# A change to a kernel

A Trainium2 kernel in raw Bass. Each change is traced through the code before it is run; then its result is given, and at the end why.

## The inputs

From the reference program:

~~~python
kernel_name = 'mk_seq_postln_d1_jaxref_r2_a62a91'
~~~

The reference program's inputs, by name, type and shape:

~~~text
L0_attn_x: float32 [4, 2048, 512]
L0_attn_fwd_log_real: float32 [128]
L0_attn_fwd_imag: float32 [128]
L0_attn_fwd_B_real: float32 [128, 512]
L0_attn_fwd_B_imag: float32 [128, 512]
L0_attn_fwd_C_real: float32 [512, 128]
L0_attn_fwd_C_imag: float32 [512, 128]
L0_attn_fwd_D: float32 [512]
L0_attn_fwd_log_Delta: float32 [128]
L0_attn_bwd_log_real: float32 [128]
L0_attn_bwd_imag: float32 [128]
L0_attn_bwd_B_real: float32 [128, 512]
L0_attn_bwd_B_imag: float32 [128, 512]
L0_attn_bwd_C_real: float32 [512, 128]
L0_attn_bwd_C_imag: float32 [512, 128]
L0_attn_bwd_D: float32 [512]
L0_attn_bwd_log_Delta: float32 [128]
L0_ffn_weight: float32 [512, 512]
~~~

## The kernel

This version passes the check below. Parts that the changes do not touch are left out, as marked.

~~~python
import concourse.bass as bass
from concourse import mybir
from contextlib import ExitStack
import numpy as np
P = 128
NB, L, H = 4, 2048, 512
T = 512
NK = L // T
HB = H // P
TB = T // P
EPS = 1e-5
LAM_MIN = 1e-6
MAGIC = 12582912.0
TWO_PI = 2 * np.pi
PI_1 = float(np.float32(6.28125))
PI_2 = float(np.float32(TWO_PI - PI_1))
PI_3 = float(np.float32(TWO_PI - PI_1 - PI_2))
PI_DOWN = float(np.nextafter(np.float32(np.pi), np.float32(0)))
F_, B_ = 0, 1
def build(nc, x_d, bt_d, ct_d, wt_d, d_d, par_d, out_d):
    f32, f32r = mybir.dt.float32, mybir.dt.float32r
    ALU = mybir.AluOpType
    ACT = mybir.ActivationFunctionType
    AX = mybir.AxisListType.X
    ctx = ExitStack()
    with ctx:
        def sb(name, shape, dt=f32):
            return ctx.enter_context(nc.sbuf_tensor(name, [P] + shape, dt))
        def sem(name):
            return ctx.enter_context(nc.semaphore(name))
        x_a = sb("x_a", [HB, T])
        x_hi = sb("x_hi", [2, HB, T], f32r)
        x_lo = sb("x_lo", [2, HB, T], f32r)
        x_b = sb("x_b", [HB, T])
        bt_hi = sb("bt_hi", [HB, 4, P], f32r)
        bt_lo = sb("bt_lo", [HB, 4, P], f32r)
        ct = sb("ct", [4, H])
        wc = sb("wc", [HB, H], f32r)
        d_sb = sb("d_sb", [2, HB])
        tab_in = sb("tab_in", [2, 2, T])
        tab_out = sb("tab_out", [2, 2, T])
# ... lines 42 to 46 left out
        prod = sb("prod", [2, 2, T])
# ... lines 48 to 65 left out
        ones = sb("ones", [P])
        small = sb("small", [64])
        minus_half = sb("minus_half", [TB])
        rho = sb("rho", [2])
        scale = sb("scale", [1])
        pu = ctx.enter_context(nc.psum_tensor("pu", [P, 2, 2, T], f32))
        py = ctx.enter_context(nc.psum_tensor("py", [P, 4, T], f32))
        bt_loaded, ct_loaded, wt_loaded, par_loaded = map(sem, (
            "bt_loaded", "ct_loaded", "wt_loaded", "par_loaded"))
        consts_ready, ident_ready = sem("consts_ready"), sem("ident_ready")
        bt_hi_ready, bt_lo_ready = sem("bt_hi_ready"), sem("bt_lo_ready")
        ct_ready = sem("ct_ready")
        exps_ready, decay_ready = sem("exps_ready"), sem("decay_ready")
        exponent_ready = sem("exponent_ready")
        phase_ready, sincos_ready = sem("phase_ready"), sem("sincos_ready")
        abs_sums, mean_abs, thresholds = sem("abs_sums"), sem("mean_abs"), sem("thresholds")
        ternary_ready, row_means, wc_ready = sem("ternary_ready"), sem("row_means"), sem("wc_ready")
        setup_step, pool_step = sem("setup_step"), sem("pool_step")
        xa_loaded = sem("xa_loaded")
        x_hi_ready, x_lo_ready = sem("x_hi_ready"), sem("x_lo_ready")
        u_done = sem("u_done")
# ... lines 87 to 100 left out
        final_ready, stored = sem("final_ready"), sem("stored")
        def first(b):
            return isinstance(b, int) and b == 0
        def last(b):
            return isinstance(b, int) and b == NB
        def chunk_a(b, k):
            return NK * b + k
        def chunk_b(b, k):
            return NK * (b - 1) + k
        def ahead(b, k):
            return last(b) and 0 < k < NK
        def outputs(b, k):
            here = range(HB if ahead(b, k) else 0, 2 * HB)
            return here, range(HB if ahead(b, k + 1) else 0)
        def following(b, k):
            return (b, k + 1) if k < NK - 1 else (b + 1, 0)
        def slot(b, pos):
            return pos + (b % 2) * (NK - 1 - 2 * pos)
        def rotations(b, k):
            if first(b):
                return 3 * k - 1 if k else 0
            begun = 3 * NK + 1 + 4 * NK * (b - 1)
            if last(b):
                return begun + k
            return begun + (4 * k - 1 if k else 0)
        def out_f_done(b, k):
            return rotations(b, k) + (3 if k == NK - 1 else 1 if last(b) or k == 0 else 2)
        def start(eng, *sems):
            for x in sems:
                eng.sem_inc(x, 16 if x is stored else 1)
        def steps(eng, step):
            for k in range(NK):
                step(0, k)
            with eng.Fori(1, NB) as b:
                for k in range(NK):
                    step(b, k)
            for k in range(NK):
                step(NB, k)
        bt_raw = s[:, :, :].rearrange("p h (c q) -> p h c q", c=4)
        wt_raw = w[:, :, :]
        abs_out, ternary = s[:, :, :], x_b[:, :, :]
        th_hi = sb("th_hi", [2], f32r)
        block = ctx.enter_context(nc.Block())
        @block.sync
        def _(sp):
            sp.dma_start(bt_raw, bt_d).then_inc(bt_loaded, 16)
            sp.dma_start(small[:, 0:6], par_d).then_inc(par_loaded, 16)
            def load_a(b, k):
                if not (first(b) and k == 0):
                    sp.wait_ge(x_lo_ready, HB * chunk_a(b, k))
                sp.dma_start(x_a[:, :, :], x_d[bass.ds((NK * b) % (NK * NB) + (NK - 1 - k), 1)]
                             .rearrange("o p h t -> p (o h) t")).then_inc(xa_loaded, 16)
            load_a(0, 0)
            def step(b, k):
                if first(b) and k == 0:
                    sp.dma_start(wt_raw, wt_d).then_inc(wt_loaded, 16)
                    sp.dma_start(ct[:, :, :], ct_d).then_inc(ct_loaded, 16)
                    sp.dma_start(d_sb[:, :, :], d_d).then_inc(ct_loaded, 16)
                if not last(b):
                    load_a(*following(b, k))
                if first(b) and k == NK - 1:
                    sp.wait_ge(wc_ready, HB)
                    sp.dma_start(x_b[:, :, :], x_d[0]).then_inc(xb_loaded, 16)
                if not first(b) and not (last(b) and k == NK - 1):
                    if last(b):
                        sp.wait_ge(y_read, 2 * HB * (chunk_b(b, k) + 1))
                    sp.wait_ge(s_added, 1 + 2 * HB * chunk_b(b, k) + (HB if last(b) else 2 * HB))
                    sp.dma_start(x_b[:, :, :], x_d[bass.ds(chunk_b(b, k) + 1, 1)]
                                 .rearrange("o p h t -> p (o h) t")).then_inc(xb_loaded, 16)
            steps(sp, step)
            sp.wait_ge(stored, 16 + 16 * (NB * NK + 1))
        @block.tensor
        def _(pe):
            start(pe, y_done, ff_done)
            def u_products(b, k, directions=(F_, B_)):
                for d in directions:
                    if not (first(b) and k == 0):
                        pe.wait_ge(rotated, rotations(b, k) - (k == 0 or d == F_))
                    if first(b) and k == 0:
                        pe.wait_ge(bt_hi_ready, 1)
                        pe.wait_ge(bt_lo_ready, 1)
                    for c in range(2):
                        acc = pu[:, d, c, :]
                        for h in range(HB):
                            if d == 0 and c == 0:
                                pe.wait_ge(x_hi_ready, HB * chunk_a(b, k) + h + 1)
                            nc.tensor.matmul(acc, bt_lo[:, h, 2 * d + c, :], x_hi[:, k % 2, h, :],
                                             start=(h == 0), stop=False)
                            nc.tensor.matmul(acc, bt_hi[:, h, 2 * d + c, :], x_hi[:, k % 2, h, :],
                                             start=False, stop=False)
                    for c in range(2):
                        acc = pu[:, d, c, :]
                        for h in range(HB):
                            if d == 0 and c == 0:
                                pe.wait_ge(x_lo_ready, HB * chunk_a(b, k) + h + 1)
                            mm = nc.tensor.matmul(acc, bt_hi[:, h, 2 * d + c, :], x_lo[:, k % 2, h, :],
                                                  start=False, stop=(h == HB - 1))
                    mm.then_inc(u_done, 1)
            def y_products(b, k, directions=(F_, B_)):
                n = chunk_b(b, k)
                for d in directions:
                    if d == F_:
                        pe.wait_ge(rotated, rotations(b, k) - (0 if last(b) and k else 2))
                    elif k == 0:
                        pe.wait_ge(rotated, rotations(b, 0))
                    if d == B_ and ahead(b, k) and k > 1:
                        pe.wait_ge(y_read, 2 * HB * (n - 1) + HB)
                    for h in range(HB):
                        if d == B_ and ahead(b, k):
                            acc = pu[:, h // 2, h % 2, :]
                        else:
                            acc = py[:, h, :]
                            if d == F_ and h < 2:
                                pe.wait_ge(w_ready, 1 + TB * n - 1 + h)
                            elif d == F_:
                                pe.wait_ge(t_squared, 1 + TB * n - 3 + h)
                            else:
                                pe.wait_ge(y_read, 2 * HB * n + h + 1)
                        for c in range(2):
                            states = (st_f[:, c, :] if d == F_ else
                                      st_b[:, bass.ds(slot(b - 1, k), 1), c, :].rearrange("p o t -> p (o t)"))
                            mm = nc.tensor.matmul(acc, ct[:, 2 * d + c, P * h:P * h + P], states,
                                                  start=(c == 0), stop=(c == 1))
                        mm.then_inc(y_done, 1)
            def feed_forward(b, k):
# ... lines 226 to 241 left out
                def low(t):
                    for h in range(HB):
                        if t == 0:
                            pe.wait_ge(s_lo_ready, HB * n + h + 1)
                        mm = nc.tensor.matmul(py[:, t % 2, :], s_lo[:, h, P * t:P * t + P], wc[:, h, :],
                                              start=False, stop=(h == HB - 1))
                    mm.then_inc(ff_done, 1)
                transpose(0)
                pe.wait_ge(s_hi_ready, HB * (n + 1))
                high(0)
                transpose(1)
# ... lines 253 to 259 left out
            def mean_setup():
                pe.wait_ge(abs_sums, 1)
                pe.wait_ge(consts_ready, 1)
                nc.tensor.matmul(py[:, 0, 0:1], ones[:, :], small[:, 40:41], start=True, stop=True)\
                  .then_inc(mean_abs, 1)
            def row_means_setup():
                pe.wait_ge(ternary_ready, 1)
                for h in range(HB):
                    mm = nc.tensor.matmul(py[:, 1, :], ones[:, :], x_b[:, h, :],
                                          start=(h == 0), stop=(h == HB - 1))
                mm.then_inc(row_means, 1)
            def step(b, k):
                if first(b):
                    u_products(b, k)
                elif last(b):
                    y_products(b, k, [F_] if ahead(b, k) else [F_, B_])
                    if ahead(b, k + 1):
                        y_products(b, k + 1, [B_])
                elif k < NK - 1:
                    y_products(b, k)
                    u_products(b, k)
                else:
                    u_products(b, k, [F_])
                    y_products(b, k)
                    u_products(b, k, [B_])
                if not first(b):
                    feed_forward(b, k)
                if first(b) and k == 0:
                    mean_setup()
                if first(b) and k == 2:
                    row_means_setup()
                if first(b) and k == 3:
                    pe.wait_ge(wc_ready, HB)
                    pe.wait_ge(ct_ready, 1)
                    pe.wait_ge(ident_ready, 2)
            steps(pe, step)
        @block.scalar
        def _(act):
            start(act, t_squared, stored)
            act.wait_ge(bt_loaded, 16)
            nc.scalar.activation(bt_hi[:, :, :, :], bt_raw, ACT.Copy).then_inc(bt_hi_ready, 1)
            def weights_setup():
                act.wait_ge(wt_loaded, 16)
                act.wait_ge(bt_lo_ready, 1)
                nc.scalar.activation(abs_out, wt_raw, ACT.Abs, accum_out=small[:, 40:41]).then_inc(abs_sums, 1)
                act.wait_ge(ct_loaded, 32)
                for c in (1, 3):
                    neg = nc.scalar.activation(ct[:, c, :], ct[:, c, :], ACT.Copy, scale=-1.0)
                neg.then_inc(ct_ready, 1)
            def x_high(b, k):
                if not (first(b) and k < 2):
                    act.wait_ge(u_done, 2 * (chunk_a(b, k) - 1))
                act.wait_ge(xa_loaded, 16 * (chunk_a(b, k) + 1))
                for h in range(HB):
                    nc.scalar.activation(x_hi[:, k % 2, h, :], x_a[:, h, :], ACT.Copy).then_inc(x_hi_ready, 1)
            def final(b, k):
                n = chunk_b(b, k)
                act.wait_ge(shift_ready, n + 1)
                halves = 2 if last(b) and k == NK - 1 else 1
                rows = TB // halves
                for i in range(halves):
# ... lines 321 to 324 left out
                    fin.then_inc(final_ready, 1)
                    act.wait_ge(final_ready, n + 1 + i)
                    act.dma_start(out_d[bass.ds(n, 1), P * ts[0]:P * (ts[-1] + 1), :]
                                  .rearrange("o (t p) h -> p (o t) h", p=P), w[:, ts[0]:ts[-1] + 1, :])\
                       .then_inc(stored, 16)
            x_high(0, 0)
            def step(b, k):
                if first(b) and k == 0:
                    act.wait_ge(phase_ready, 1)
                    for d in (F_, B_):
                        nc.scalar.activation(tab_out[:, d, 1, :], prod[:, d, 0, :], ACT.Sin)
                        sc = nc.scalar.activation(tab_out[:, d, 0, :], prod[:, d, 1, :], ACT.Sin, scale=-1.0)
                    sc.then_inc(sincos_ready, 1)
                    weights_setup()
                if not first(b):
                    n = chunk_b(b, k)
                    def s_high(h):
                        act.wait_ge(s_added, 1 + 2 * HB * n + HB + h + 1)
                        nc.scalar.activation(s_hi[:, h, :], s[:, h, :], ACT.Copy).then_inc(s_hi_ready, 1)
                    def gelu(n, j):
                        act.wait_ge(y_read, 2 * HB * n + j + 1)
                        nc.scalar.activation(y[:, j, :], y[:, j, :], ACT.Gelu).then_inc(gelu_ready, 1)
                    here, early = outputs(b, k)
                    for j in here:
                        if k and j == (6 if last(b) else 0 if k == NK - 1 else 2):
                            final(b, k - 1)
                        gelu(n, j)
                        if j >= HB + 2:
                            s_high(j - HB - 2)
                    s_high(HB - 2)
                    s_high(HB - 1)
                if not last(b):
                    x_high(*following(b, k))
                if not first(b):
                    for t in range(TB):
                        act.wait_ge(t_done, TB * n + t + 1)
                        act.wait_ge(w_ready, 1 + TB * n + max(t - 1, 0))
                        bank = py[:, 2 + t % 2, :]
                        nc.scalar.activation(s_t[:, t % 2, :], bank, ACT.Copy,
                                             accum_out=sums[:, 0, t:t + 1]).then_inc(t_copied, 1)
                        act.wait_ge(t_copied, TB * n + t + 1)
                        nc.scalar.activation(bank, bank, ACT.Square,
                                             accum_out=sums[:, 1, t:t + 1]).then_inc(t_squared, 1)
                    for j in early:
                        gelu(n + 1, j)
                    if k == NK - 1:
                        final(b, k)
            steps(act, step)
        @block.gpsimd
        def _(pool):
            start(pool, s_added)
            count = [0]
            def link(ins):
                count[0] += 1
                ins.then_inc(pool_step, 1)
                pool.wait_ge(pool_step, count[0])
            nc.gpsimd.memset(minus_half[:, :], -0.5)
            link(nc.gpsimd.memset(small[:, 44:48], float(np.e)))
            pool.wait_ge(par_loaded, 16)
            nc.gpsimd.tensor_tensor(small[:, 8:12], small[:, 44:48], small[:, 0:4], ALU.pow).then_inc(exps_ready, 1)
            nc.gpsimd.memset(ones[:, :], 1.0 / H).then_inc(consts_ready, 1)
            nc.gpsimd.memset(ident[:, :], 0.0).then_inc(ident_ready, 1)
            pool.wait_ge(ident_ready, 1)
            nc.gpsimd.affine_select(out=ident[:, :], in_=ident[:, :], compare_op=ALU.not_equal, fill=1.0,
                                    base=0, pattern=[[-1, P]], channel_multiplier=1).then_inc(ident_ready, 1)
            pool.wait_ge(exponent_ready, 1)
            nc.gpsimd.tensor_tensor(rho[:, :], small[:, 44:46], small[:, 12:14], ALU.pow).then_inc(decay_ready, 1)
            def ternary_setup():
                pool.wait_ge(thresholds, 1)
                link(nc.gpsimd.tensor_scalar(x_b[:, :, :], wt_raw, small[:, 41:42], None, ALU.is_gt))
                link(nc.gpsimd.tensor_scalar(wt_raw, wt_raw, small[:, 42:43], None, ALU.is_lt))
                nc.gpsimd.tensor_tensor(x_b[:, :, :], x_b[:, :, :], wt_raw, ALU.subtract).then_inc(ternary_ready, 1)
            def x_low(b, k):
                for h in range(HB):
                    pool.wait_ge(x_hi_ready, HB * chunk_a(b, k) + h + 1)
                    nc.gpsimd.tensor_tensor(x_lo[:, k % 2, h, :], x_a[:, h, :], x_hi[:, k % 2, h, :].bitcast(f32),
                                            ALU.subtract)\
                      .then_inc(x_lo_ready, 1)
            def norm_factors(b, k):
                n = chunk_b(b, k)
                pool.wait_ge(var_ready, n + 1)
                nc.gpsimd.tensor_tensor(rstd[:, :], var_e[:, :], minus_half[:, :], ALU.pow).then_inc(rstd_ready, 1)
                pool.wait_ge(rstd_ready, n + 1)
                nc.gpsimd.tensor_tensor(shift[:, :], neg_mean[:, :], rstd[:, :], ALU.mult).then_inc(shift_ready, 1)
            x_low(0, 0)
            def step(b, k):
                if not first(b):
                    here, early = outputs(b, k)
                    if k and not last(b):
                        norm_factors(b, k - 1)
                    n = chunk_b(b, k)
                    def s_low(h):
                        pool.wait_ge(s_hi_ready, HB * n + h + 1)
                        nc.gpsimd.tensor_tensor(s_lo[:, h, :], s[:, h, :], s_hi[:, h, :].bitcast(f32),
                                                ALU.subtract).then_inc(s_lo_ready, 1)
                    def add(n, j):
                        h = j % HB
                        if j == 0:
                            pool.wait_ge(xb_loaded, 16 * (n + 1))
                            pool.wait_ge(ff_done, 1 + TB * n)
                        pool.wait_ge(gelu_ready, 2 * HB * n + j + 1)
                        if j >= HB:
                            pool.wait_ge(s_added, 1 + 2 * HB * n + h + 1)
                        nc.gpsimd.tensor_tensor(s[:, h, :], (x_b if j < HB else s)[:, h, :], y[:, j, :],
                                                ALU.add).then_inc(s_added, 1)
                    for j in here:
                        add(n, j)
                    for h in range(HB):
                        s_low(h)
                if not last(b):
                    x_low(*following(b, k))
                if first(b) and k == 0:
                    ternary_setup()
                if not first(b):
                    for j in early:
                        add(n + 1, j)
                    if k == NK - 1 or last(b):
                        norm_factors(b, k)
            steps(pool, step)
        @block.vector
        def _(dve):
            start(dve, w_ready)
            count = [0]
            def link(ins):
                count[0] += 1
                ins.then_inc(setup_step, 1)
                dve.wait_ge(setup_step, count[0])
            V = nc.vector
            def tables_setup():
# ... lines 454 to 456 left out
                link(V.tensor_copy(jv[:, 1, ::-1], jv[:, 0, :]))
                dve.wait_ge(exps_ready, 1)
                delta, theta = small[:, 10:12], small[:, 14:16]
                link(V.scalar_tensor_tensor(out=small[:, 12:14], in0=small[:, 8:10], scalar=-1.0, in1=delta,
                                            op0=ALU.mult, op1=ALU.mult))
                V.tensor_tensor(theta, small[:, 4:6], delta, ALU.mult).then_inc(exponent_ready, 1)
                dve.wait_ge(exponent_ready, 1)
                turns, th_lo = small[:, 16:18], small[:, 20:22]
                link(V.tensor_scalar(turns, theta, 1 / TWO_PI, MAGIC, ALU.mult, ALU.add))
                link(V.tensor_scalar(turns, turns, MAGIC, None, ALU.subtract))
                for part in (PI_1, PI_2, PI_3):
                    link(V.scalar_tensor_tensor(out=theta, in0=turns, scalar=-part, in1=theta,
                                                op0=ALU.mult, op1=ALU.add))
                link(V.tensor_copy(th_hi[:, :], theta))
                link(V.tensor_tensor(th_lo, theta, th_hi[:, :].bitcast(f32), ALU.subtract))
                for d in (F_, B_):
                    ph, q = prod[:, d, 0, :], prod[:, d, 1, :]
                    link(V.tensor_scalar(ph, jv[:, d, :], th_hi[:, d:d + 1].bitcast(f32), None, ALU.mult))
                    link(V.tensor_scalar(q, jv[:, d, :], theta[:, d:d + 1], 1 / TWO_PI, ALU.mult, ALU.mult))
                    link(V.tensor_scalar(q, q, MAGIC, MAGIC, ALU.add, ALU.subtract))
# ... lines 477 to 479 left out
                                                op0=ALU.mult, op1=ALU.add))
                    link(V.tensor_scalar(ph, ph, PI_DOWN, -PI_DOWN, ALU.min, ALU.max))
                    link(V.scalar_tensor_tensor(out=q, in0=ph, scalar=-1.0, in1=ph, op0=ALU.mult, op1=ALU.max))
                    op = V.tensor_scalar(q, q, float(np.pi / 2), None, ALU.subtract)
                op.then_inc(phase_ready, 1)
                a, b_, m, keep = small[:, 22:24], small[:, 4:6], small[:, 24:26], small[:, 26:28]
                link(V.tensor_tensor(a, small[:, 8:10], small[:, 8:10], ALU.mult))
                link(V.tensor_tensor(m, b_, b_, ALU.mult))
                link(V.tensor_tensor(m, m, a, ALU.add))
                link(V.tensor_scalar(m, m, LAM_MIN ** 2, None, ALU.is_lt))
                link(V.tensor_scalar(keep, m, -1.0, 1.0, ALU.mult, ALU.add))
                link(V.tensor_scalar(m, m, LAM_MIN, None, ALU.mult))
                link(V.scalar_tensor_tensor(out=a, in0=small[:, 8:10], scalar=-1.0, in1=keep,
                                            op0=ALU.mult, op1=ALU.mult))
                link(V.tensor_tensor(a, a, m, ALU.add))
                bb = small[:, 28:30]
                link(V.tensor_tensor(bb, b_, keep, ALU.mult))
                den, t0 = small[:, 30:32], small[:, 32:34]
                link(V.tensor_tensor(den, a, a, ALU.mult))
                link(V.tensor_tensor(t0, bb, bb, ALU.mult))
                link(V.tensor_tensor(den, den, t0, ALU.add))
                link(V.reciprocal(den, den))
                dve.wait_ge(sincos_ready, 1)
                dve.wait_ge(decay_ready, 1)
                lr, li, g = small[:, 34:36], small[:, 36:38], small[:, 48:52]
                for d, j in ((F_, 0), (B_, T - 1)):
                    link(V.tensor_tensor(lr[:, d:d + 1], tab_out[:, d, 0, j:j + 1], rho[:, d:d + 1], ALU.mult))
                    link(V.tensor_tensor(li[:, d:d + 1], tab_out[:, d, 1, j:j + 1], rho[:, d:d + 1], ALU.mult))
                link(V.tensor_scalar(lr, lr, -1.0, None, ALU.add))
                link(V.tensor_tensor(g[:, 0:2], lr, a, ALU.mult))
                link(V.tensor_tensor(t0, li, bb, ALU.mult))
                link(V.tensor_tensor(g[:, 0:2], g[:, 0:2], t0, ALU.add))
                link(V.tensor_tensor(g[:, 2:4], li, a, ALU.mult))
                link(V.tensor_tensor(t0, lr, bb, ALU.mult))
                link(V.tensor_tensor(g[:, 2:4], g[:, 2:4], t0, ALU.subtract))
                link(V.tensor_tensor(g[:, 0:2], g[:, 0:2], den, ALU.mult))
                link(V.tensor_tensor(g[:, 2:4], g[:, 2:4], den, ALU.mult))
                for d in (F_, B_):
                    gr, gi = g[:, d:d + 1], g[:, 2 + d:3 + d]
                    cos, sin = tab_out[:, d, 0, :], tab_out[:, d, 1, :]
                    link(V.tensor_scalar(prod[:, 0, 0, :], sin, gi, None, ALU.mult))
                    link(V.tensor_scalar(prod[:, 0, 1, :], sin, gr, None, ALU.mult))
                    link(V.scalar_tensor_tensor(out=tab_in[:, d, 0, :], in0=cos, scalar=gr, in1=prod[:, 0, 0, :],
                                                op0=ALU.mult, op1=ALU.add))
                    link(V.scalar_tensor_tensor(out=tab_in[:, d, 1, :], in0=cos, scalar=gi, in1=prod[:, 0, 1, :],
                                                op0=ALU.mult, op1=ALU.subtract))
            def ternary_setup():
                dve.wait_ge(mean_abs, 1)
                link(V.tensor_scalar(scale[:, :], py[:, 0, 0:1], 1.0 / H, EPS, ALU.mult, ALU.max))
                link(V.tensor_scalar(small[:, 41:42], scale[:, :], 0.5, None, ALU.mult))
                V.tensor_scalar(small[:, 42:43], scale[:, :], -0.5, None, ALU.mult).then_inc(thresholds, 1)
            def centre_setup():
                dve.wait_ge(row_means, 1)
                for h in range(HB):
                    V.tensor_tensor(wc[:, h, :], x_b[:, h, :], py[:, 1, :], ALU.subtract).then_inc(wc_ready, 1)
            def wide(table):
                return table.to_broadcast([P, 2, T])
            def rotate_in(b, k, d, done):
                n = 2 * chunk_a(b, k) + d
                dve.wait_ge(rotated, done)
                dve.wait_ge(u_done, n + 1)
                V.tensor_tensor(prod[:, 0, :, :], pu[:, d, :, :], wide(tab_in[:, d, 0:1, :]), ALU.mult)
                V.tensor_tensor(pu[:, d, :, :], pu[:, d, :, :], wide(tab_in[:, d, 1:2, :]), ALU.mult)\
                 .then_inc(in_products, 1)
                dve.wait_ge(in_products, n + 1)
                if d == F_:
                    sl = bass.ds(slot(b, NK - 1 - k), 1)
                    re, im = v_f[:, sl, 0, :], v_f[:, sl, 1, :]
                    re, im = (v.rearrange("p o t -> p (o t)") for v in (re, im))
                else:
                    re, im = v_b[:, 0, :], v_b[:, 1, :]
                V.tensor_tensor(re, prod[:, 0, 0, :], pu[:, d, 1, :], ALU.subtract)
                V.tensor_tensor(im, prod[:, 0, 1, :], pu[:, d, 0, :], ALU.add).then_inc(rotated, 1)
            def rotate_out(n, d, re, im, z_ready, products):
                dve.wait_ge(z_ready, n + 1)
# ... lines 555 to 587 left out
            def out_f(b, k):
                n = chunk_b(b, k)
                rotate_out(n, F_, st_f[:, 0, :], st_f[:, 1, :], zf_ready, outf_products)
            def read_y(b, k, j):
                n = chunk_b(b, k)
                half, h = divmod(j, HB)
                d = 1 - half if ahead(b, k) else half
                bank = pu[:, h // 2, h % 2, :] if ahead(b, k) and d == B_ else py[:, h, :]
                if j == 0:
                    dve.wait_ge(xb_loaded, 16 * (n + 1))
                if k:
                    dve.wait_ge(s_added, 1 + 2 * HB * n - (2 * HB - 1 - j))
                elif j == 0:
                    dve.wait_ge(s_added, 1 + 2 * HB * n)
                dve.wait_ge(y_done, 1 + 2 * HB * n + j + 1)
                V.scalar_tensor_tensor(out=y[:, j, :], in0=x_b[:, h, :], scalar=d_sb[:, d, h:h + 1],
                                       in1=bank, op0=ALU.mult, op1=ALU.add).then_inc(y_read, 1)
            def norm(b, k, between=()):
# ... lines 606 to 635 left out
                V.scalar_tensor_tensor(out=var_e[:, :], in0=mean_sq[:, :], scalar=EPS, in1=gap_sq[:, :],
                                       op0=ALU.mult, op1=ALU.add).then_inc(eps_var, 1)
                dve.wait_ge(eps_var, n + 1)
                V.tensor_scalar(var_e[:, :], var_e[:, :], 1 / H, EPS * EPS, ALU.mult, ALU.add).then_inc(var_ready, 1)
            def step(b, k):
                fill = []
                done = rotations(b, k)
                def backward(b, k, done):
                    return [lambda: scan_b(b, k, 0, done), lambda: scan_b(b, k, 1, done), lambda: out_b(b, k)]
                if k and not last(b):
                    fill = backward(b, k - 1, done)
                if not first(b):
                    if not last(b) and k == NK - 1:
                        while fill:
                            fill.pop(0)()
                        fill = [lambda: rotate_in(b, k, F_, out_f_done(b, k) - 2)]
                    here, early = outputs(b, k)
                    for j in here:
                        read_y(b, k, j)
                        if fill:
                            fill.pop(0)()
                while fill:
                    fill.pop(0)()
                if first(b) and k == 1:
                    ternary_setup()
                if first(b) and k == 3:
                    centre_setup()
                def next_forward():
                    nb, nk = (b, k + 1) if k < NK - 1 else (b + 1, 0)
                    before = out_f_done(b, k) - 1
                    scan_f(nb, nk, 0, before)
                    scan_f(nb, nk, 1, before)
                    out_f(nb, nk)
                if not first(b) and k < NK - 1:
                    next_forward()
                if not last(b):
                    if k < NK - 1:
                        done = done + (k > 0) if first(b) else out_f_done(b, k)
                        rotate_in(b, k, F_, done)
                        rotate_in(b, k, B_, done + 1)
                    else:
                        if first(b):
                            rotate_in(b, k, F_, out_f_done(b, k) - 2)
                        next_forward()
                        rotate_in(b, k, B_, out_f_done(b, k))
                        fill = backward(b, k, out_f_done(b, k) + 1)
                        if first(b):
                            for op in fill:
                                op()
                if not first(b):
                    for j in early:
                        read_y(b, k + 1, j)
                    norm(b, k, fill)
            dve.wait_ge(bt_hi_ready, 1)
            V.tensor_tensor(bt_lo[:, :, :, :], bt_raw, bt_hi[:, :, :, :].bitcast(f32), ALU.subtract).then_inc(bt_lo_ready, 1)
            tables_setup()
            steps(dve, step)
def kernel(**inputs):
    import numpy as _np
    import concourse.bacc as _bacc
# ... lines 696 to 710 left out
    args = [nc.dram_tensor(f"{n}_dram", v.shape, _mybir.dt.from_np(v.dtype), kind="ExternalInput").ap()
            for n, v in arrays.items()]
    out = nc.dram_tensor("out_dram", (NB * NK, T, H), _mybir.dt.float32, kind="ExternalOutput").ap()
# ... lines 714 to 717 left out
~~~

## The check

Each version is built for the chip and then run in the instruction-level simulator with its race detector on. The run must end, and the outputs must be finite and agree with the reference within bounds. A version can fail by a data race, a semaphore race, a deadlock, NaN or inf, wrong values, a read of memory that it has not written, or a refusal by the build. The simulator fills memory that was never written with NaN and refuses most reads of bytes that still belong to an earlier tile.

## Change 1, to the kernel above

~~~diff
--- before.py
+++ after.py
@@ -75,7 +75,9 @@
         consts_ready, ident_ready = sem("consts_ready"), sem("ident_ready")
         bt_hi_ready, bt_lo_ready = sem("bt_hi_ready"), sem("bt_lo_ready")
         ct_ready = sem("ct_ready")
-        exps_ready, decay_ready = sem("exps_ready"), sem("decay_ready")
+        exps_ready, decay_ready, theta_ready = sem("exps_ready"), sem("decay_ready"), sem("theta_ready")
+        first_sincos, modulus_ready, inverse_ready = map(sem, ("first_sincos", "modulus_ready", "inverse_ready"))
+        gain_ready, table_products = sem("gain_ready"), sem("table_products")
         exponent_ready = sem("exponent_ready")
         phase_ready, sincos_ready = sem("phase_ready"), sem("sincos_ready")
         abs_sums, mean_abs, thresholds = sem("abs_sums"), sem("mean_abs"), sem("thresholds")
@@ -137,14 +139,18 @@
             for k in range(NK):
                 step(NB, k)
         bt_raw = s[:, :, :].rearrange("p h (c q) -> p h c q", c=4)
-        wt_raw = w[:, :, :]
-        abs_out, ternary = s[:, :, :], x_b[:, :, :]
+        wt_raw = y[:, 0:HB, :]
+        ternary = w[:, :, :]
+        phase = y[:, HB:2 * HB, :].rearrange("p (d c) t -> p d c t", d=2)
         th_hi = sb("th_hi", [2], f32r)
+        lam_re, is_small, keep, lam_im = small[:, 22:24], small[:, 24:26], small[:, 26:28], small[:, 28:30]
+        modulus, temp = small[:, 30:32], small[:, 32:34]
+        lr, li, gain = small[:, 34:36], small[:, 36:38], small[:, 48:52]
         block = ctx.enter_context(nc.Block())
         @block.sync
         def _(sp):
+            sp.dma_start(small[:, 0:6], par_d).then_inc(par_loaded, 16)
             sp.dma_start(bt_raw, bt_d).then_inc(bt_loaded, 16)
-            sp.dma_start(small[:, 0:6], par_d).then_inc(par_loaded, 16)
             def load_a(b, k):
                 if not (first(b) and k == 0):
                     sp.wait_ge(x_lo_ready, HB * chunk_a(b, k))
@@ -159,7 +165,6 @@
                 if not last(b):
                     load_a(*following(b, k))
                 if first(b) and k == NK - 1:
-                    sp.wait_ge(wc_ready, HB)
                     sp.dma_start(x_b[:, :, :], x_d[0]).then_inc(xb_loaded, 16)
                 if not first(b) and not (last(b) and k == NK - 1):
                     if last(b):
@@ -176,24 +181,25 @@
                 for d in directions:
                     if not (first(b) and k == 0):
                         pe.wait_ge(rotated, rotations(b, k) - (k == 0 or d == F_))
-                    if first(b) and k == 0:
+                    if first(b) and k == 0 and d == F_:
                         pe.wait_ge(bt_hi_ready, 1)
-                        pe.wait_ge(bt_lo_ready, 1)
                     for c in range(2):
-                        acc = pu[:, d, c, :]
                         for h in range(HB):
                             if d == 0 and c == 0:
                                 pe.wait_ge(x_hi_ready, HB * chunk_a(b, k) + h + 1)
-                            nc.tensor.matmul(acc, bt_lo[:, h, 2 * d + c, :], x_hi[:, k % 2, h, :],
+                            nc.tensor.matmul(pu[:, d, c, :], bt_hi[:, h, 2 * d + c, :], x_hi[:, k % 2, h, :],
                                              start=(h == 0), stop=False)
-                            nc.tensor.matmul(acc, bt_hi[:, h, 2 * d + c, :], x_hi[:, k % 2, h, :],
+                    if first(b) and k == 0:
+                        pe.wait_ge(bt_lo_ready, d + 1)
+                    for c in range(2):
+                        for h in range(HB):
+                            nc.tensor.matmul(pu[:, d, c, :], bt_lo[:, h, 2 * d + c, :], x_hi[:, k % 2, h, :],
                                              start=False, stop=False)
                     for c in range(2):
-                        acc = pu[:, d, c, :]
                         for h in range(HB):
                             if d == 0 and c == 0:
                                 pe.wait_ge(x_lo_ready, HB * chunk_a(b, k) + h + 1)
-                            mm = nc.tensor.matmul(acc, bt_hi[:, h, 2 * d + c, :], x_lo[:, k % 2, h, :],
+                            mm = nc.tensor.matmul(pu[:, d, c, :], bt_hi[:, h, 2 * d + c, :], x_lo[:, k % 2, h, :],
                                                   start=False, stop=(h == HB - 1))
                     mm.then_inc(u_done, 1)
             def y_products(b, k, directions=(F_, B_)):
@@ -265,7 +271,7 @@
             def row_means_setup():
                 pe.wait_ge(ternary_ready, 1)
                 for h in range(HB):
-                    mm = nc.tensor.matmul(py[:, 1, :], ones[:, :], x_b[:, h, :],
+                    mm = nc.tensor.matmul(py[:, 1, :], ones[:, :], ternary[:, h, :],
                                           start=(h == 0), stop=(h == HB - 1))
                 mm.then_inc(row_means, 1)
             def step(b, k):
@@ -296,12 +302,26 @@
         @block.scalar
         def _(act):
             start(act, t_squared, stored)
+            act.wait_ge(theta_ready, 1)
+            nc.scalar.activation(small[:, 60:62], small[:, 56:58], ACT.Sin)
+            nc.scalar.activation(small[:, 58:60], small[:, 62:64], ACT.Sin, scale=-1.0).then_inc(first_sincos, 1)
             act.wait_ge(bt_loaded, 16)
             nc.scalar.activation(bt_hi[:, :, :, :], bt_raw, ACT.Copy).then_inc(bt_hi_ready, 1)
+            def tables_setup():
+                for d in (F_, B_):
+                    act.wait_ge(phase_ready, d + 1)
+                    nc.scalar.activation(tab_out[:, d, 1, :], phase[:, d, 0, :], ACT.Sin)
+                    nc.scalar.activation(tab_out[:, d, 0, :], phase[:, d, 1, :], ACT.Sin, scale=-1.0)\
+                      .then_inc(sincos_ready, 1)
+                    if d == F_:
+                        act.wait_ge(gain_ready, 1)
+                    act.wait_ge(sincos_ready, d + 1)
+                    nc.scalar.activation(phase[:, d, 0, :], tab_out[:, d, 1, :], ACT.Copy, scale=gain[:, 2 + d:3 + d])
+                    nc.scalar.activation(phase[:, d, 1, :], tab_out[:, d, 1, :], ACT.Copy, scale=gain[:, d:d + 1])\
+                      .then_inc(table_products, 1)
             def weights_setup():
                 act.wait_ge(wt_loaded, 16)
-                act.wait_ge(bt_lo_ready, 1)
-                nc.scalar.activation(abs_out, wt_raw, ACT.Abs, accum_out=small[:, 40:41]).then_inc(abs_sums, 1)
+                nc.scalar.activation(ternary, wt_raw, ACT.Abs, accum_out=small[:, 40:41]).then_inc(abs_sums, 1)
                 act.wait_ge(ct_loaded, 32)
                 for c in (1, 3):
                     neg = nc.scalar.activation(ct[:, c, :], ct[:, c, :], ACT.Copy, scale=-1.0)
@@ -330,12 +350,7 @@
             x_high(0, 0)
             def step(b, k):
                 if first(b) and k == 0:
-                    act.wait_ge(phase_ready, 1)
-                    for d in (F_, B_):
-                        nc.scalar.activation(tab_out[:, d, 1, :], prod[:, d, 0, :], ACT.Sin)
-                        sc = nc.scalar.activation(tab_out[:, d, 0, :], prod[:, d, 1, :], ACT.Sin, scale=-1.0)
-                    sc.then_inc(sincos_ready, 1)
-                    weights_setup()
+                    tables_setup()
                 if not first(b):
                     n = chunk_b(b, k)
                     def s_high(h):
@@ -355,6 +370,8 @@
                     s_high(HB - 1)
                 if not last(b):
                     x_high(*following(b, k))
+                if first(b) and k == 0:
+                    weights_setup()
                 if not first(b):
                     for t in range(TB):
                         act.wait_ge(t_done, TB * n + t + 1)
@@ -387,13 +404,58 @@
             pool.wait_ge(ident_ready, 1)
             nc.gpsimd.affine_select(out=ident[:, :], in_=ident[:, :], compare_op=ALU.not_equal, fill=1.0,
                                     base=0, pattern=[[-1, P]], channel_multiplier=1).then_inc(ident_ready, 1)
+            def tt(out, a, b_, op):
+                link(nc.gpsimd.tensor_tensor(out, a, b_, op))
+            def ts(out, a, s1, s2, op1, op2=None):
+                link(nc.gpsimd.tensor_scalar(out, a, s1, s2, op1, op2) if op2 else
+                     nc.gpsimd.tensor_scalar(out, a, s1, s2, op1))
+            def modulus_setup():
+                pool.wait_ge(exps_ready, 1)
+                tt(lam_re, small[:, 8:10], small[:, 8:10], ALU.mult)
+                tt(is_small, small[:, 4:6], small[:, 4:6], ALU.mult)
+                tt(is_small, is_small, lam_re, ALU.add)
+                ts(is_small, is_small, LAM_MIN ** 2, None, ALU.is_lt)
+                ts(keep, is_small, -1.0, 1.0, ALU.mult, ALU.add)
+                ts(is_small, is_small, LAM_MIN, None, ALU.mult)
+                tt(lam_re, small[:, 8:10], keep, ALU.mult)
+                tt(lam_re, is_small, lam_re, ALU.subtract)
+                tt(lam_im, small[:, 4:6], keep, ALU.mult)
+                tt(modulus, lam_re, lam_re, ALU.mult)
+                tt(temp, lam_im, lam_im, ALU.mult)
+                nc.gpsimd.tensor_tensor(modulus, modulus, temp, ALU.add).then_inc(modulus_ready, 1)
+            def gain_setup():
+                pool.wait_ge(first_sincos, 1)
+                pool.wait_ge(decay_ready, 1)
+                tt(lr, small[:, 58:60], rho[:, :], ALU.mult)
+                tt(li, small[:, 60:62], rho[:, :], ALU.mult)
+                ts(lr, lr, -1.0, None, ALU.add)
+                tt(gain[:, 0:2], lr, lam_re, ALU.mult)
+                tt(temp, li, lam_im, ALU.mult)
+                tt(gain[:, 0:2], gain[:, 0:2], temp, ALU.add)
+                tt(gain[:, 2:4], li, lam_re, ALU.mult)
+                tt(temp, lr, lam_im, ALU.mult)
+                tt(gain[:, 2:4], gain[:, 2:4], temp, ALU.subtract)
+                pool.wait_ge(inverse_ready, 1)
+                nc.gpsimd.tensor_tensor(gain[:, 0:2], gain[:, 0:2], modulus, ALU.mult)
+                nc.gpsimd.tensor_tensor(gain[:, 2:4], gain[:, 2:4], modulus, ALU.mult).then_inc(gain_ready, 1)
+            modulus_setup()
             pool.wait_ge(exponent_ready, 1)
             nc.gpsimd.tensor_tensor(rho[:, :], small[:, 44:46], small[:, 12:14], ALU.pow).then_inc(decay_ready, 1)
+            def weights_low(d):
+                pool.wait_ge(bt_hi_ready, 1)
+                c = slice(2 * d, 2 * d + 2)
+                nc.gpsimd.tensor_tensor(bt_lo[:, :, c, :], bt_raw[:, :, c, :], bt_hi[:, :, c, :].bitcast(f32),
+                                        ALU.subtract).then_inc(bt_lo_ready, 1)
             def ternary_setup():
                 pool.wait_ge(thresholds, 1)
-                link(nc.gpsimd.tensor_scalar(x_b[:, :, :], wt_raw, small[:, 41:42], None, ALU.is_gt))
+                link(nc.gpsimd.tensor_scalar(ternary, wt_raw, small[:, 41:42], None, ALU.is_gt))
                 link(nc.gpsimd.tensor_scalar(wt_raw, wt_raw, small[:, 42:43], None, ALU.is_lt))
-                nc.gpsimd.tensor_tensor(x_b[:, :, :], x_b[:, :, :], wt_raw, ALU.subtract).then_inc(ternary_ready, 1)
+                nc.gpsimd.tensor_tensor(ternary, ternary, wt_raw, ALU.subtract).then_inc(ternary_ready, 1)
+            def centre_setup():
+                pool.wait_ge(row_means, 1)
+                for h in range(HB):
+                    nc.gpsimd.tensor_tensor(wc[:, h, :], ternary[:, h, :], py[:, 1, :], ALU.subtract)\
+                      .then_inc(wc_ready, 1)
             def x_low(b, k):
                 for h in range(HB):
                     pool.wait_ge(x_hi_ready, HB * chunk_a(b, k) + h + 1)
@@ -406,7 +468,10 @@
                 nc.gpsimd.tensor_tensor(rstd[:, :], var_e[:, :], minus_half[:, :], ALU.pow).then_inc(rstd_ready, 1)
                 pool.wait_ge(rstd_ready, n + 1)
                 nc.gpsimd.tensor_tensor(shift[:, :], neg_mean[:, :], rstd[:, :], ALU.mult).then_inc(shift_ready, 1)
+            weights_low(F_)
+            gain_setup()
             x_low(0, 0)
+            weights_low(B_)
             def step(b, k):
                 if not first(b):
                     here, early = outputs(b, k)
@@ -431,9 +496,11 @@
                         add(n, j)
                     for h in range(HB):
                         s_low(h)
+                if first(b) and k == NK - 1:
+                    centre_setup()
                 if not last(b):
                     x_low(*following(b, k))
-                if first(b) and k == 0:
+                if first(b) and k == 1:
                     ternary_setup()
                 if not first(b):
                     for j in early:
@@ -467,10 +534,15 @@
                 for part in (PI_1, PI_2, PI_3):
                     link(V.scalar_tensor_tensor(out=theta, in0=turns, scalar=-part, in1=theta,
                                                 op0=ALU.mult, op1=ALU.add))
+                first_sin, first_cos = small[:, 56:58], small[:, 62:64]
+                link(V.tensor_scalar(first_sin, theta, PI_DOWN, -PI_DOWN, ALU.min, ALU.max))
+                link(V.scalar_tensor_tensor(out=first_cos, in0=first_sin, scalar=-1.0, in1=first_sin,
+                                            op0=ALU.mult, op1=ALU.max))
+                V.tensor_scalar(first_cos, first_cos, float(np.pi / 2), None, ALU.subtract).then_inc(theta_ready, 1)
                 link(V.tensor_copy(th_hi[:, :], theta))
                 link(V.tensor_tensor(th_lo, theta, th_hi[:, :].bitcast(f32), ALU.subtract))
                 for d in (F_, B_):
-                    ph, q = prod[:, d, 0, :], prod[:, d, 1, :]
+                    ph, q = phase[:, d, 0, :], phase[:, d, 1, :]
                     link(V.tensor_scalar(ph, jv[:, d, :], th_hi[:, d:d + 1].bitcast(f32), None, ALU.mult))
                     link(V.tensor_scalar(q, jv[:, d, :], theta[:, d:d + 1], 1 / TWO_PI, ALU.mult, ALU.mult))
                     link(V.tensor_scalar(q, q, MAGIC, MAGIC, ALU.add, ALU.subtract))
@@ -480,58 +552,24 @@
                                                 op0=ALU.mult, op1=ALU.add))
                     link(V.tensor_scalar(ph, ph, PI_DOWN, -PI_DOWN, ALU.min, ALU.max))
                     link(V.scalar_tensor_tensor(out=q, in0=ph, scalar=-1.0, in1=ph, op0=ALU.mult, op1=ALU.max))
-                    op = V.tensor_scalar(q, q, float(np.pi / 2), None, ALU.subtract)
-                op.then_inc(phase_ready, 1)
-                a, b_, m, keep = small[:, 22:24], small[:, 4:6], small[:, 24:26], small[:, 26:28]
-                link(V.tensor_tensor(a, small[:, 8:10], small[:, 8:10], ALU.mult))
-                link(V.tensor_tensor(m, b_, b_, ALU.mult))
-                link(V.tensor_tensor(m, m, a, ALU.add))
-                link(V.tensor_scalar(m, m, LAM_MIN ** 2, None, ALU.is_lt))
-                link(V.tensor_scalar(keep, m, -1.0, 1.0, ALU.mult, ALU.add))
-                link(V.tensor_scalar(m, m, LAM_MIN, None, ALU.mult))
-                link(V.scalar_tensor_tensor(out=a, in0=small[:, 8:10], scalar=-1.0, in1=keep,
-                                            op0=ALU.mult, op1=ALU.mult))
-                link(V.tensor_tensor(a, a, m, ALU.add))
-                bb = small[:, 28:30]
-                link(V.tensor_tensor(bb, b_, keep, ALU.mult))
-                den, t0 = small[:, 30:32], small[:, 32:34]
-                link(V.tensor_tensor(den, a, a, ALU.mult))
-                link(V.tensor_tensor(t0, bb, bb, ALU.mult))
-                link(V.tensor_tensor(den, den, t0, ALU.add))
-                link(V.reciprocal(den, den))
-                dve.wait_ge(sincos_ready, 1)
-                dve.wait_ge(decay_ready, 1)
-                lr, li, g = small[:, 34:36], small[:, 36:38], small[:, 48:52]
-                for d, j in ((F_, 0), (B_, T - 1)):
-                    link(V.tensor_tensor(lr[:, d:d + 1], tab_out[:, d, 0, j:j + 1], rho[:, d:d + 1], ALU.mult))
-                    link(V.tensor_tensor(li[:, d:d + 1], tab_out[:, d, 1, j:j + 1], rho[:, d:d + 1], ALU.mult))
-                link(V.tensor_scalar(lr, lr, -1.0, None, ALU.add))
-                link(V.tensor_tensor(g[:, 0:2], lr, a, ALU.mult))
-                link(V.tensor_tensor(t0, li, bb, ALU.mult))
-                link(V.tensor_tensor(g[:, 0:2], g[:, 0:2], t0, ALU.add))
-                link(V.tensor_tensor(g[:, 2:4], li, a, ALU.mult))
-                link(V.tensor_tensor(t0, lr, bb, ALU.mult))
-                link(V.tensor_tensor(g[:, 2:4], g[:, 2:4], t0, ALU.subtract))
-                link(V.tensor_tensor(g[:, 0:2], g[:, 0:2], den, ALU.mult))
-                link(V.tensor_tensor(g[:, 2:4], g[:, 2:4], den, ALU.mult))
-                for d in (F_, B_):
-                    gr, gi = g[:, d:d + 1], g[:, 2 + d:3 + d]
-                    cos, sin = tab_out[:, d, 0, :], tab_out[:, d, 1, :]
-                    link(V.tensor_scalar(prod[:, 0, 0, :], sin, gi, None, ALU.mult))
-                    link(V.tensor_scalar(prod[:, 0, 1, :], sin, gr, None, ALU.mult))
-                    link(V.scalar_tensor_tensor(out=tab_in[:, d, 0, :], in0=cos, scalar=gr, in1=prod[:, 0, 0, :],
-                                                op0=ALU.mult, op1=ALU.add))
-                    link(V.scalar_tensor_tensor(out=tab_in[:, d, 1, :], in0=cos, scalar=gi, in1=prod[:, 0, 1, :],
-                                                op0=ALU.mult, op1=ALU.subtract))
+                    V.tensor_scalar(q, q, float(np.pi / 2), None, ALU.subtract).then_inc(phase_ready, 1)
+                    if d == F_:
+                        dve.wait_ge(modulus_ready, 1)
+                        V.reciprocal(modulus, modulus).then_inc(inverse_ready, 1)
+            def tab_in_setup(d):
+                dve.wait_ge(table_products, d + 1)
+                if d == F_:
+                    dve.wait_ge(gain_ready, 1)
+                cos = tab_out[:, d, 0, :]
+                V.scalar_tensor_tensor(out=tab_in[:, d, 0, :], in0=cos, scalar=gain[:, d:d + 1],
+                                       in1=phase[:, d, 0, :], op0=ALU.mult, op1=ALU.add)
+                link(V.scalar_tensor_tensor(out=tab_in[:, d, 1, :], in0=cos, scalar=gain[:, 2 + d:3 + d],
+                                            in1=phase[:, d, 1, :], op0=ALU.mult, op1=ALU.subtract))
             def ternary_setup():
                 dve.wait_ge(mean_abs, 1)
                 link(V.tensor_scalar(scale[:, :], py[:, 0, 0:1], 1.0 / H, EPS, ALU.mult, ALU.max))
                 link(V.tensor_scalar(small[:, 41:42], scale[:, :], 0.5, None, ALU.mult))
                 V.tensor_scalar(small[:, 42:43], scale[:, :], -0.5, None, ALU.mult).then_inc(thresholds, 1)
-            def centre_setup():
-                dve.wait_ge(row_means, 1)
-                for h in range(HB):
-                    V.tensor_tensor(wc[:, h, :], x_b[:, h, :], py[:, 1, :], ALU.subtract).then_inc(wc_ready, 1)
             def wide(table):
                 return table.to_broadcast([P, 2, T])
             def rotate_in(b, k, d, done):
@@ -656,10 +694,6 @@
                             fill.pop(0)()
                 while fill:
                     fill.pop(0)()
-                if first(b) and k == 1:
-                    ternary_setup()
-                if first(b) and k == 3:
-                    centre_setup()
                 def next_forward():
                     nb, nk = (b, k + 1) if k < NK - 1 else (b + 1, 0)
                     before = out_f_done(b, k) - 1
@@ -672,7 +706,11 @@
                     if k < NK - 1:
                         done = done + (k > 0) if first(b) else out_f_done(b, k)
                         rotate_in(b, k, F_, done)
+                        if first(b) and k == 0:
+                            tab_in_setup(B_)
                         rotate_in(b, k, B_, done + 1)
+                        if first(b) and k == 0:
+                            ternary_setup()
                     else:
                         if first(b):
                             rotate_in(b, k, F_, out_f_done(b, k) - 2)
@@ -686,9 +724,8 @@
                     for j in early:
                         read_y(b, k + 1, j)
                     norm(b, k, fill)
-            dve.wait_ge(bt_hi_ready, 1)
-            V.tensor_tensor(bt_lo[:, :, :, :], bt_raw, bt_hi[:, :, :, :].bitcast(f32), ALU.subtract).then_inc(bt_lo_ready, 1)
             tables_setup()
+            tab_in_setup(F_)
             steps(dve, step)
 def kernel(**inputs):
     import numpy as _np
~~~

### Trace

1. The hunks in order.
- Semaphores: adds `theta_ready`, `first_sincos`, `modulus_ready`, `inverse_ready`, `gain_ready`, `table_products`.
- Aliases: `wt_raw` moves from `w` to `y[:, 0:HB, :]`, `ternary` becomes `w`, `phase` is `y[:, HB:2*HB]`; names for `small` columns 22 to 38 and 48 to 52.
- sync: the parameter load goes first; the wait on `wc_ready` before the first `x_b` load goes.
- tensor: `u_products` reordered as hi·hi, lo·hi, hi·lo; `bt_lo_ready` counted per direction; row means read `ternary`.
- scalar: two early Sin instructions on `small`, `tables_setup` per direction, `weights_setup` moved after `x_high(0, 1)`.
- gpsimd: `modulus_setup`, `gain_setup`, `weights_low`, `ternary_setup` at k == 1, and `centre_setup`, which reads `py[:, 1, :]`.
- vector: early phase, one reciprocal, `tab_in_setup`; loses `bt_lo`, the gain chain and `centre_setup`.

2. Operand legality of the new gpsimd instructions. `centre_setup` is now `nc.gpsimd.tensor_tensor(wc[:, h, :], ternary[:, h, :], py[:, 1, :], ALU.subtract)`. The buffer `py` is declared by `nc.psum_tensor("py", [P, 4, T], f32)`. Does any line copy that bank to SBUF first? `row_means_setup` writes `py[:, 1, :]` by matmul and increments `row_means`; the gpsimd block waits on it and names the PSUM bank directly as in1. The Trainium skill's PSUM page says GpSimd has no PSUM port and that any GpSimd op with a PSUM operand fails the back end's verifier. The call is traced unconditionally in `step(0, 3)`, since `first(b) and k == NK - 1` holds with NK = 4. This is met while the kernel is built, on every schedule.

3. Other gpsimd operands. `weights_low` reads `bt_raw` (in `s`) and `bt_hi`, and writes `bt_lo`: SBUF. `modulus_setup` and `gain_setup` use `small` and `rho`: SBUF. `ternary_setup` uses `w` and `y`: SBUF. Only `centre_setup` touches PSUM.

4. Early Sin. Vector writes columns 56:58 and 62:64, with links before the last write, which increments `theta_ready`. Scalar waits for 1, then writes 60:62 and 58:60 and increments `first_sincos`. Does the increment on the second activation cover the first? ScalarE is a strict FIFO, and the increment fires at completion of the later one. Pool reads 58:62 after `first_sincos >= 1`. Columns 56 to 63 do not meet 48:52 or 40:43. `small` has 64 columns, so 62:64 is the end and stays within bounds.

5. Gain chain. `modulus_setup` waits `exps_ready`, incremented by Pool itself on the exponent instruction, and each step is linked until `modulus_ready`. Vector waits that, takes the reciprocal, and increments `inverse_ready`; Pool waits it before multiplying. The two final multiplies write disjoint column pairs; `gain_ready` sits on the second only. Could the first still be unfinished? Both use identical partitions, so each Q7 core does its share in order, and the second completes only when all eight cores finish. That closes for values.

The column `temp` (32:34) is last written in `modulus_setup` and read by the unlinked add. `gain_setup` rewrites `temp` after many linked instructions, and the wait for `first_sincos` lies between as well. No overlap remains.

6. Possible cycle in setup. Vector's `tables_setup` waits `exps_ready`, then `modulus_ready` after the first direction's phases. Pool reaches `modulus_setup` needing, besides its own instructions, only `par_loaded`, and `exps_ready` is its own. `decay_ready` needs `exponent_ready` from vector, issued early. Pool's `weights_low(F_)` needs `bt_hi_ready`; scalar issues that after `theta_ready`, which vector issues before its `modulus_ready` wait. Pool's `gain_setup` needs `inverse_ready`, from vector after `modulus_ready` and F phases. Scalar runs `x_high(0, 0)`, then `tables_setup`, waiting `phase_ready >= 1` and `gain_ready >= 1`; all have earlier sources. `x_low(0, 0)` follows `gain_setup`. No cycle is found.

7. `tables_setup` on scalar: `sincos_ready` increments per d and scalar waits d + 1 before reading `tab_out` again. It rewrites `phase[:, d, 0, :]`, previously read by its own Sin, whose completion that wait covers. Vector's `tab_in_setup(d)` waits `table_products >= d + 1`. Both products are ordered by the FIFO and the increment is on the second. For d = 1 the value is 2, set once scalar reaches the second pass. The first `tab_in` write has no increment of its own, but the linked second one follows it in order.

8. `u_products`: `start` is on h == 0 of the first loop, `stop` on the last hi·lo product, per bank `pu[:, d, c, :]`. Each bank starts once; other banks hold separate zero regions. `bt_lo_ready` waits 1 for d = 0 and 2 for d = 1. Pool's second increment comes after `x_low(0, 0)`, which needs only scalar's `x_high(0, 0)`. `bt_hi_ready` is waited only at d == F_, which suffices for the later direction in the same queue.

9. Weights. `wt_raw` lies in `y[:, 0:HB]` and phases in the other half, so the weight load by sync cannot overwrite the tables. `ternary` in `w` is first written as the Abs output, then by Pool after `thresholds`, which descends from `abs_sums` through `mean_setup`. The first x block load into `x_b` without `wc_ready` is safe, because `ternary` no longer lives there. Whether `w` and `y` are first reused only after centring rests on `norm` and `final`, which are partly left out; `read_y` writes `y` after PE's y products, and PE waits `wc_ready, HB` at k == 3 before them.

Pool's `centre_setup` at k == 3 waits `row_means`, from PE at k == 2 after `ternary_ready`, from Pool at k == 1; PE's k == 2 products need `x_low` results Pool issued earlier. That chain also closes.

10. Weighing. The synchronisation traced closes, and no NaN source or read-before-write was found. The fault met first, certain and independent of schedule, is the gpsimd subtract with in1 in PSUM. The forecast is a refusal when the kernel is built for the chip.

Verdict before the run: the build refuses it (chance of passing: 3 in 100).

### Result

The version was refused by the build.

~~~text
ValueError: I-2353 (InstTensorTensor): ins[1], tensor 'py', is in PSUM, which the Pool engine (nc.gpsimd) cannot read or write, and the compiler refuses it. Issue this instruction on nc.vector or nc.scalar, or give it a tensor in SBUF
  line 510, in _: steps(pool, step)
  line 135, in steps: step(0, k)
  line 500, in step: centre_setup()
  line 457, in centre_setup: nc.gpsimd.tensor_tensor(wc[:, h, :], ternary[:, h, :], py[:, 1, :], ALU.subtract)\
~~~

## Trying a fix

Step 2 found it: the message's ins[1], tensor py, is `py[:, 1, :]` in PSUM, read by Pool in `centre_setup` (line 457), called from line 500. The repair can issue that subtraction on an engine that reaches PSUM; Vector needs no staging buffer or extra semaphore.

~~~diff
--- before.py
+++ after.py
@@ -452,9 +452,4 @@
                 link(nc.gpsimd.tensor_scalar(wt_raw, wt_raw, small[:, 42:43], None, ALU.is_lt))
                 nc.gpsimd.tensor_tensor(ternary, ternary, wt_raw, ALU.subtract).then_inc(ternary_ready, 1)
-            def centre_setup():
-                pool.wait_ge(row_means, 1)
-                for h in range(HB):
-                    nc.gpsimd.tensor_tensor(wc[:, h, :], ternary[:, h, :], py[:, 1, :], ALU.subtract)\
-                      .then_inc(wc_ready, 1)
             def x_low(b, k):
                 for h in range(HB):
@@ -497,6 +492,4 @@
                     for h in range(HB):
                         s_low(h)
-                if first(b) and k == NK - 1:
-                    centre_setup()
                 if not last(b):
                     x_low(*following(b, k))
@@ -571,4 +564,8 @@
                 link(V.tensor_scalar(small[:, 41:42], scale[:, :], 0.5, None, ALU.mult))
                 V.tensor_scalar(small[:, 42:43], scale[:, :], -0.5, None, ALU.mult).then_inc(thresholds, 1)
+            def centre_setup():
+                dve.wait_ge(row_means, 1)
+                for h in range(HB):
+                    V.tensor_tensor(wc[:, h, :], ternary[:, h, :], py[:, 1, :], ALU.subtract).then_inc(wc_ready, 1)
             def wide(table):
                 return table.to_broadcast([P, 2, T])
@@ -695,4 +692,6 @@
                 while fill:
                     fill.pop(0)()
+                if first(b) and k == NK - 1:
+                    centre_setup()
                 def next_forward():
                     nb, nk = (b, k + 1) if k < NK - 1 else (b + 1, 0)
~~~

Vector may read the PSUM bank, and `row_means` orders both the matmul and Pool's ternary writes before it. The four increments of `wc_ready` remain, so PE's wait still closes. Its sources lie at steps 0 to 2, so no cycle appears. The risk is a second fault behind the refusal: the aliases of `w` and `y` against left-out lines, or a race in the new table setup. The traced orders favour a pass. Chance of passing: 80 in 100.

The patched version passed the check.

The patch cures the fault: no printed gpsimd instruction names `py` now. The pass also bears out, in the simulator, the moved weights, the new table setup and the left-out lines, though the patched version was not run on a chip. It gives up one part of the change, the centring on Pool: Vector again waits on `row_means` at k = 3 and does the four subtractions. The rest stays, and no other printed place needs mending.

## Why change 1 failed

The rule that decides the case is stated by the message and by the Trainium skill's PSUM page: GpSimd can neither read nor write PSUM. Before the change the same subtraction was `V.tensor_tensor(...)` in the vector block. Vector may read PSUM, and nothing else protected the line.

On a chip. The build refuses this version, so no program exists and nothing reaches a chip.

The trace in hindsight. The forecast was right, and step 2 decided it. Step 3 holds too.

Step 5 is right about the column `temp`. After the unlinked add to `modulus`, four linked instructions, on `lr`, `li`, `lr` and `gain[:, 0:2]`, come before the first rewrite of `temp`. They suffice, since those instructions follow the add in the queue and their links are waited on.

Step 9 rested partly on the left-out `norm` and `final`. The refusal settled the operand alone. The patched version then ran with the setup of steps 4 to 8 unchanged, and the race detector found nothing there. For the centring it tested Vector's order, not the Pool order that the end of step 9 traced.

To carry over. When a change moves an instruction to gpsimd, check the declaration of every operand: one in PSUM is refused, input or output alike, so the instruction has to stay on an engine that can access PSUM that way, or the operand has to be in SBUF, with such an engine copying the data between the two.
